# Transformer stack: layer norm, attention, rotary attention and feed-forward blocks

A Trainium2 kernel in raw Bass, and a series of changes to it. Each change is traced through the code, then its result is given.

The kernel keeps the activations `x` in SBUF and passes normalised, transposed features through DRAM scratch to the attention stages, splitting operands into high and low parts so that three products stand for one. Each attention body `t` covers two head pairs, that is four groups of 512 queries, in four windows `u` of four steps `b`; projection, scores, row sums and output projection of different groups overlap. PE runs the matmuls, ACT the exponentials and the PSUM copies, DVE the maxima and residual adds, Pool the weight splits, sums and scaling, and SP most of the transfers. The PSUM tile `ps_t` has two halves: half 0 takes the query and key projections, half 1 the value projections, row sums and output projections in turn. Counting semaphores, most with thresholds from `due`, order the engines; `live` drops work outside the valid range in the warm-up and final bodies.

## The inputs

The reference program's inputs, by name, type and shape:

~~~text
L0_attn_a_x: float32 [4, 1024, 256]
L0_attn_a_kernel: float32 [3, 16, 256, 64]
L0_attn_a_WO: float32 [1, 1024, 256]
L0_attn_b_w_down_q: float32 [128, 256]
L0_attn_b_w_down_kv: float32 [128, 256]
L0_attn_b_w_up_q: float32 [1024, 128]
L0_attn_b_w_up_k: float32 [1024, 128]
L0_attn_b_w_up_v: float32 [1024, 128]
L0_attn_b_w_out: float32 [256, 1024]
L0_attn_b_ln_scale: float32 [256]
L0_attn_b_ln_bias: float32 [256]
L0_ffn_w1: float32 [256, 1024]
L0_ffn_b1: float32 [1024]
L0_ffn_w2: float32 [1024, 256]
L0_ffn_b2: float32 [256]
~~~

## The kernel

This version passes the check below. Parts that the changes do not touch are left out, as marked.

~~~python
from contextlib import ExitStack
import numpy as np
import concourse.bass as bass
from concourse import mybir
F32 = mybir.dt.float32
F32R = mybir.dt.float32r
ACT = mybir.ActivationFunctionType
ALU = mybir.AluOpType
AX_X = mybir.AxisListType.X
P = 128
B, S, E = 4, 1024, 256
H, D = 16, 64
FF = 1024
TILES = B * S // P
BLOCK = 512
BLOCKS = B * S // BLOCK
BT = BLOCK // P
EC = E // P
FC = FF // P
KT = S // P
HALVES = S // BLOCK
EPS = 1e-5
PAIRS = H // 2
NPAIR = B * PAIRS
NGROUP = NPAIR * HALVES
BODIES = NPAIR // 2
assert B % 2 == 0 and PAIRS % 2 == 0 and KT == 8 and HALVES == 2
def due(t, per_body, c):
    value = t * per_body + c
    return max(value, 0) if isinstance(value, int) else value
def live(t, per_body, c, total):
    return not isinstance(t, int) or 0 <= per_body * t + c < total
def tile_of(tensor, index, count=1):
    return tensor[:, bass.ds(index, count), :].rearrange("p a b -> p (a b)")
def pool_round(pool, hi, src, zero):
    return pool.tensor_tensor(hi, src, zero[:].to_broadcast(list(src.shape)), ALU.add)
def split3(w_hi, w_lo):
    return (w_hi, 0), (w_lo, 0), (w_hi, 1)
class BlockNorm:
    def __init__(self, nc, ctx, name, consts):
        sb = lambda n, shape: ctx.enter_context(nc.sbuf_tensor(f"{name}_{n}", shape, F32))
        sem = lambda n: ctx.enter_context(nc.semaphore(f"{name}_{n}"))
        self.consts = consts
        self.parts = sb("parts", [P, BT, 2, 3])
        self.both, self.diff, self.sq = sb("both", [P, BT, 3]), sb("diff", [P, BT]), sb("sq", [P, BT])
        self.var = sb("var", [P, BT])
        self.ve, self.rstd, self.shift = sb("ve", [P, BT]), sb("rstd", [P, BT]), sb("shift", [P, BT])
        self.s_stats, self.s_rstd, self.s_shift = sem("s_stats"), sem("s_rstd"), sem("s_shift")
        self.s_var = sem("s_var")
    def stats(self, dve, t, c, src):
        for j in range(BT):
            dve.bn_stats(self.parts[:, j, :, :].rearrange("p a b -> p (a b)"), src(j)).then_inc(self.s_stats, 1)
        even, odd = self.parts[:, :, 0, :], self.parts[:, :, 1, :]
        dve.wait_ge(self.s_stats, due(t, 2 * BT, BT * (c + 1)))
# ... lines 55 to 57 left out
        dve.scalar_tensor_tensor(self.sq[:], self.diff[:], 0.25, self.diff[:],
                                 ALU.mult, ALU.mult).then_inc(self.s_var, 1)
        dve.wait_ge(self.s_var, due(t, 8, 4 * c + 3))
        dve.scalar_tensor_tensor(self.var[:], self.both[:, :, 2], 1.0 / E, self.sq[:],
                                 ALU.mult, ALU.add).then_inc(self.s_var, 1)
    def power(self, pool, t, c):
        zero, eps, minus_half = self.consts
        pool.wait_ge(self.s_var, due(t, 8, 4 * (c + 1)))
        pool.tensor_tensor(self.ve[:], self.var[:], eps[:].to_broadcast([P, BT]), ALU.add).then_inc(self.s_rstd, 1)
        pool.wait_ge(self.s_rstd, due(t, 4, 2 * c + 1))
        pool.tensor_tensor(self.rstd[:], self.ve[:], minus_half[:].to_broadcast([P, BT]), ALU.pow).then_inc(self.s_rstd, 1)
    def shifts(self, dve, t, c):
        dve.wait_ge(self.s_rstd, due(t, 4, 2 * c + 2))
        dve.scalar_tensor_tensor(self.shift[:], self.both[:, :, 1], -0.5, self.rstd[:],
                                 ALU.mult, ALU.mult).then_inc(self.s_shift, 1)
        dve.wait_ge(self.s_shift, due(t, 2, c + 1))
    def apply(self, dve, j, dst, src):
        return dve.tensor_scalar(dst, src, self.rstd[:, j:j + 1], self.shift[:, j:j + 1], ALU.mult, ALU.add)
def run_bodies(eng, window, bodies, ahead):
    if ahead:
        window(eng, -1, 1)
    for u in range(2):
        window(eng, 0, u)
    with eng.Fori(1, bodies - 1) as t:
        for u in range(2):
            window(eng, t, u)
    for u in range(2):
        window(eng, bodies - 1, u)
    window(eng, bodies, 0)
def transpose_block(pe, dst, h, ident, done):
    for c in range(EC):
        for j in range(BT):
            mm = pe.transpose(dst[:, c, j * P:(j + 1) * P], h[:, j, c * P:(c + 1) * P], ident[:])
        mm.then_inc(done, 1)
def store_block(eng, scratch, t, c, src, done):
    u = c % 2
    eng.dma_start(scratch[t + c // 2, :, :, u * BLOCK:(u + 1) * BLOCK].bitcast(F32),
                 src.bitcast(F32)).then_inc(done, 16)
def load_ahead(sp, scratch, ahead):
    feat, s_feat = ahead
    sp.dma_start(feat[:].bitcast(F32), scratch[0].bitcast(F32)).then_inc(s_feat, 16)
def features_a(nc, x_in, x, ident, consts, scratch, ahead):
    with ExitStack() as ctx:
        sb = lambda n, shape, dt=F32: ctx.enter_context(nc.sbuf_tensor(f"fa_{n}", shape, dt))
        sem = lambda n: ctx.enter_context(nc.semaphore(f"fa_{n}"))
# ... lines 103 to 105 left out
        ps = ctx.enter_context(nc.psum_tensor("fa_ps", [P, 2, EC, BLOCK], F32))
# ... lines 107 to 109 left out
        def dve_window(dve, t, u):
            if live(t, 2, u, BLOCKS):
                dve.wait_ge(s_x[u], due(t, 16, 16))
                dve.tensor_copy(h[:, u, :, :], x[:, bass.ds(t * 2 * BT + u * BT, BT), :]).then_inc(s_h, 1)
                dve.wait_ge(s_h, due(t, 2 * (BT + 1), (BT + 1) * u + 1))
# ... lines 115 to 121 left out
        def lo(dve, t, c):
            for k in range(EC):
                dve.wait_ge(s_hi, due(t, 2 * EC, EC * c + k + 1))
                dve.tensor_tensor(hT[:, c % 2, 2 * k + 1, :], ps[:, c % 2, k, :],
                                  hT[:, c % 2, 2 * k, :].bitcast(F32), ALU.subtract).then_inc(s_lo, 1)
        def pool_window(pool, t, u):
            if live(t, 2, u, BLOCKS):
                norm.power(pool, t, u)
        def pe_window(pe, t, u):
            if live(t, 2, u, BLOCKS):
                pe.wait_ge(s_h, due(t, 2 * (BT + 1), (BT + 1) * (u + 1)))
                pe.wait_ge(s_lo, due(t, 2 * EC, EC * (u - 1)))
                transpose_block(pe, ps[:, u, :, :], h[:, u, :, :], ident, s_t)
        def act_window(act, t, u):
            if live(t, 2, u, BLOCKS):
                act.wait_ge(s_out[u], due(t, 16, 0))
                for k in range(EC):
                    act.wait_ge(s_t, due(t, 2 * EC, EC * u + k + 1))
                    act.activation(hT[:, u, 2 * k, :], ps[:, u, k, :], ACT.Copy).then_inc(s_hi, 1)
            if live(t, 2, u - 1, BLOCKS):
                act.wait_ge(s_lo, due(t, 2 * EC, EC * u))
                store_block(act, scratch, t, u - 1, hT[:, (u - 1) % 2, :, :], s_out[(u - 1) % 2])
        def sp_window(sp, t, u):
            if live(t, 2, u, BLOCKS):
                sp.wait_ge(s_x[u], due(t, 16, 0))
                sp.dma_start(x[:, bass.ds(t * 2 * BT + u * BT, BT), :],
                             tiles[:, bass.ds(t * 2 * BT + u * BT, BT), :]).then_inc(s_x[u], 16)
        block = ctx.enter_context(nc.Block())
        @block.sync
        def _(sp):
            run_bodies(sp, sp_window, BLOCKS // 2, False)
            for s in s_out:
                sp.wait_ge(s, 16)
            load_ahead(sp, scratch, ahead)
        @block.gpsimd
        def _(pool):
            run_bodies(pool, pool_window, BLOCKS // 2, False)
        @block.vector
        def _(dve):
            run_bodies(dve, dve_window, BLOCKS // 2, False)
        @block.scalar
        def _(act):
            run_bodies(act, act_window, BLOCKS // 2, False)
            for s in s_out:
                act.wait_ge(s, 16 * BLOCKS // 2)
        @block.tensor
        def _(pe):
            run_bodies(pe, pe_window, BLOCKS // 2, False)
def ffn(nc, name, x, ident, consts, w1, b1, w2, b2, out=None, inner=None):
    with ExitStack() as ctx:
        sb = lambda n, shape, dt=F32: ctx.enter_context(nc.sbuf_tensor(f"{name}_{n}", shape, dt))
        psum = lambda n, shape: ctx.enter_context(nc.psum_tensor(f"{name}_{n}", shape, F32))
        sem = lambda n: ctx.enter_context(nc.semaphore(f"{name}_{n}"))
        LAG, GR = 3, 4
        CHUNKS = BLOCKS * FC
# ... lines 177 to 206 left out
        def x_tile(t, c, j):
            return tile_of(x, t * 2 * BT + c * BT + j)
        def w1_products(pe, t, c):
# ... lines 210 to 215 left out
            for i, (k, w, part) in enumerate(prods):
                mm = pe.matmul(pf[:, c % 2, :], w[:, k, cols], hT[:, b % 2, 2 * k + part, :],
                               start=i == 0, stop=i == len(prods) - 1)
            mm.then_inc(s_f, 1)
        def w2_products(pe, t, c):
            f, b = c % FC, c // FC
# ... lines 222 to 224 left out
            for j in range(BT):
# ... lines 226 to 228 left out
                for i, (a, w) in enumerate(((gh, w2h), (gh, w2l), (gl, w2h))):
                    mm = pe.matmul(py[:, j, 0:E], a[:, c % GR, rows], w[:, f, :],
                                   start=f == 0 and i == 0, stop=f == FC - 1 and i == 2)
            mm.then_inc(s_y, 1)
        def pe_window(pe, t, u):
            for s in range(FC):
                c = FC * u + s
                if live(t, 2 * FC, c, CHUNKS):
                    w1_products(pe, t, c)
                if live(t, 2 * FC, c - LAG, CHUNKS):
                    w2_products(pe, t, c - LAG)
                if s == 0 and inner is not None and live(t, 2, u - 2, BLOCKS):
                    if isinstance(t, int) and t == 1 and u == 0:
                        pe.wait_ge(s_wds, 2)
                    pe.wait_ge(s_h2lo, due(t, 2 * EC, EC * (u - 1)))
                    pe.wait_ge(s_hf, due(t, 2 * EC, EC * (u - 1)))
                    for which in range(2):
                        prods = [(k, w, part) for k in range(EC) for w, part in split3(wdh, wdl)]
                        for i, (k, w, part) in enumerate(prods):
                            mm = pe.matmul(pt[:, which, :], w[:, k, which, :], h2T[:, 2 * k + part, :],
                                           start=i == 0, stop=i == len(prods) - 1)
                        mm.then_inc(s_c, 1)
                if s == 2 and live(t, 2, u + 1, BLOCKS):
                    pe.wait_ge(s_h, due(t, 2 * BT, BT * (u + 2)))
                    if inner is not None:
                        pe.wait_ge(s_clo, due(t, 4, 2 * (u - 1)))
                    pe.wait_ge(s_lo, due(t, 2 * EC, EC * (u + 1)))
                    transpose_block(pe, pt, h, ident, s_t)
                if s == 6 and inner is not None and live(t, 2, u - 1, BLOCKS):
                    pe.wait_ge(s_h2, due(t, 2 * BT, BT * u))
                    if live(t, 2, u + 1, BLOCKS):
                        pe.wait_ge(s_lo, due(t, 2 * EC, EC * (u + 2)))
                    else:
                        pe.wait_ge(s_clo, due(t, 4, 2 * (u - 1)))
                    transpose_block(pe, pt, h2, ident, s_t2)
        def act_window(act, t, u):
            for s in range(FC):
                c = FC * u + s
                if live(t, 2 * FC, c, CHUNKS):
                    f = c % FC
                    act.wait_ge(s_f, due(t, 2 * FC, c + 1))
                    act.wait_ge(s_gl, due(t, 2 * FC, c - GR + 1))
                    act.activation(g[:, c % GR, :], pf[:, c % 2, :], ACT.Gelu,
                                   bias=b1s[:, f:f + 1]).then_inc(s_g, 1)
                    act.wait_ge(s_g, due(t, 2 * FC, c + 1))
                    act.wait_ge(s_y, due(t, 2 * FC, c - GR + 1))
                    act.activation(gh[:, c % GR, :], g[:, c % GR, :], ACT.Copy).then_inc(s_gh, 1)
                if s == 1 and inner is not None and live(t, 2, u - 2, BLOCKS):
                    act.wait_ge(s_out, due(t, 32, 16 * (u - 2)))
                    for which in range(2):
                        act.wait_ge(s_c, due(t, 4, 2 * (u - 2) + which + 1))
                        act.activation(cT[:, 2 * which, :], pt[:, which, :], ACT.Copy).then_inc(s_chi, 1)
                if s == 2 and live(t, 2, u + 1, BLOCKS):
                    act.wait_ge(s_f, due(t, 2 * FC, FC * u))
                    for k in range(EC):
                        act.wait_ge(s_t, due(t, 2 * EC, EC * (u + 1) + k + 1))
                        act.activation(hT[:, (u + 1) % 2, 2 * k, :], pt[:, k, :], ACT.Copy).then_inc(s_hi, 1)
                if s == 6 and inner is not None and live(t, 2, u - 1, BLOCKS):
                    for k in range(EC):
                        act.wait_ge(s_t2, due(t, 2 * EC, EC * (u - 1) + k + 1))
                        act.wait_ge(s_h2lo, due(t, 2 * EC, EC * (u - 2) + k + 1))
                        act.activation(hf[:, k, :], pt[:, k, :], ACT.Identity, bias=affine[:, EC + k:EC + k + 1],
                                       scale=affine[:, k:k + 1]).then_inc(s_hf, 1)
                    for k in range(EC):
                        act.wait_ge(s_hf, due(t, 2 * EC, EC * (u - 1) + k + 1))
                        act.wait_ge(s_c, due(t, 4, 2 * (u - 1)))
                        act.activation(h2T[:, 2 * k, :], hf[:, k, :], ACT.Copy).then_inc(s_h2hi, 1)
        def dve_window(dve, t, u):
            for s in range(FC):
# ... lines 298 to 310 left out
                if s == 1 and inner is not None and live(t, 2, u - 2, BLOCKS):
                    for which in range(2):
                        dve.wait_ge(s_chi, due(t, 4, 2 * (u - 2) + which + 1))
                        dve.tensor_tensor(cT[:, 2 * which + 1, :], pt[:, which, :],
                                          cT[:, 2 * which, :].bitcast(F32), ALU.subtract).then_inc(s_clo, 1)
                if s == 3 and live(t, 2, u + 1, BLOCKS):
                    for k in range(EC):
# ... lines 318 to 365 left out
        def sp_window(sp, t, u):
            if out is not None and live(t, 2, u - 1, BLOCKS):
                tiles = out.rearrange("(n p) e -> p n e", p=P)
                sp.wait_ge(s_xa, due(t, 2 * BT, BT * u))
                sp.dma_start(tiles[:, bass.ds(t * 2 * BT + (u - 1) * BT, BT), :], xnew[:]).then_inc(s_res, 16)
            if inner is not None and live(t, 2, u - 2, BLOCKS):
                sp.wait_ge(s_clo, due(t, 4, 2 * (u - 1)))
                store_block(sp, scratch, t, u - 2, cT[:], s_out)
# ... lines 374 to 391 left out
        def halves(w):
            n = w.shape[1] // 2
            return [w[:, i * n:(i + 1) * n, :].rearrange("p a b -> p (a b)") for i in range(2)]
# ... lines 395 to 406 left out
        def _(act):
            act_window(act, -1, 1)
            for s, hi, raw in ((s_w[0], w1h, w1r), (s_w[1], w2h, w2r)):
                act.wait_ge(s, 16)
                for a, b in zip(halves(hi), halves(raw)):
                    act.activation(a, b, ACT.Copy).then_inc(s_whi, 1)
            act.wait_ge(s_bias, 32)
            if inner is not None:
# ... lines 415 to 431 left out
        def _(pe):
            pe_window(pe, -1, 1)
            pe.wait_ge(s_wlo, 2)
            run_bodies(pe, pe_window, BLOCKS // 2, False)
            if inner is not None:
                pe_window(pe, BLOCKS // 2, 1)
def attention(nc, name, x, scratch, ahead, w_qk, w_v, w_out, zero, scale, rope):
    with ExitStack() as ctx:
        sb = lambda n, shape, dt=F32: ctx.enter_context(nc.sbuf_tensor(f"{name}_{n}", shape, dt))
        psum = lambda n, shape: ctx.enter_context(nc.psum_tensor(f"{name}_{n}", shape, F32))
        sem = lambda n: ctx.enter_context(nc.semaphore(f"{name}_{n}"))
        WC, VC = w_qk.shape[2] // 2, w_v.shape[2]
        VW = 2 * P
# ... lines 445 to 479 left out
        SD = 16 * 6
        def units(u, b):
            return {1: 2 * u + 7, 3: 2 * u + 8}.get(b)
        def converted(u, b):
            return {0: 2 * u + 6, 2: 2 * u + 7}.get(b)
        def v_units(u, b):
            return {(2, 0): 4, (2, 2): 5, (3, 0): 6, (3, 2): 7}.get((u, b))
        def maxima(pe, t, c):
            g, qi, head = c // 8, (c % 8) // 2, c % 2
            pair, slot = g // 2, g % 4
            if c % 8 == 0:
                if g % 2 == 0:
                    for half in range(2):
                        pe.wait_ge(s_stack[half], due(t, 2 * SD, SD * (pair + 1)))
                pe.wait_ge(s_stack[2 + g % 2], due(t, 2 * SD, SD * (pair + 1)))
            pe.wait_ge(s_red, due(t, 32, c))
            for half in range(2):
                mm = pe.matmul(ps_x[:, half, :], q1[:, slot, head, qi:BLOCK:BT],
                               k1[:, pair % 2, head, half * BLOCK:(half + 1) * BLOCK], start=True, stop=True)
            mm.then_inc(s_m, 1)
        def scores(pe, t, u, b):
            par, slot = (u // 2) % 2, u % 4
            if b == 0:
                pe.wait_ge(s_shift, due(t, 128, 32 * (u + 1)))
            for i in range(4):
# ... lines 505 to 509 left out
                pe.matmul(ps_s[:, i % 3, :], k2[:, par, head, keys], q2[:, slot, head, :],
                          start=False, stop=True).then_inc(s_s, 1)
        def values(pe, t, w, b):
            par = (w // 2) % 2
            pe.wait_ge(s_exp, due(t, 64, 16 * w + 4 * (b + 1)))
            if b == 0:
                pe.wait_ge(s_oraw, due(t, 4, w))
                if par == 1:
                    pe.wait_ge(s_vmove, due(t, 1, w // 4 + 1))
            if par == 0:
                pe.wait_ge(s_v, due(t, 8, 8 * (w // 4) + 2 * (b + 1)))
            for i in range(2):
                kt = 2 * b + i
                for head in (i, 1 - i):
                    rows = slice(D * head, D * (head + 1))
                    mm = pe.matmul(ps_o[rows, :], v[:, par, kt, rows], p[:, b, i, head * BLOCK:(head + 1) * BLOCK],
                                   start=kt == 0, stop=kt == KT - 1)
                    if i == 1:
                        mm.then_inc(s_pv, 1)
        def row_sums(pe, t, u):
            g = u - 1
            pe.wait_ge(s_sum, due(t, 28, 7 * (g + 1)))
            pe.wait_ge(s_x, due(t, 8, 2 * (u - 2)))
            if u in (2, 3) and live(t, 1, 1, BODIES):
                pe.wait_ge(s_v, due(t, 8, 8 + 4 * (u - 1)))
            for head in range(2):
                pe.matmul(ps_t[D * head:D * (head + 1), 1, :], ones[:], rs[:, g % 2, head * BLOCK:(head + 1) * BLOCK],
                          start=True, stop=True).then_inc(s_r, 1)
        def out_project(pe, t, u, g, half):
            par = (g // 2) % 2
            pe.wait_ge(s_norm, due(t, 4, g + 1))
            pe.wait_ge(s_wor, due(t, 32, 16 * (g // 2 + 1)))
            pe.wait_ge(s_x, due(t, 8, 2 * g + half))
            if half == 0 and live(t, 4, g + 1, NGROUP):
                pe.wait_ge(s_rb, due(t, 4, g + 2))
            if half == 1 and u in (2, 3) and live(t, 1, 1, BODIES):
                pe.wait_ge(s_v, due(t, 8, 8 + 4 * (u - 2) + 2))
            for i in range(2):
                qi = 2 * half + i
                mm = pe.matmul(ps_t[:, 1, i * E:(i + 1) * E], o[:, g % 4, qi * P:(qi + 1) * P], wo[:, par, :],
                               start=True, stop=True)
            mm.then_inc(s_o, 1)
        def project_qk(pe, t, u, n):
            pair, which, half = n // 4, (n % 4) // 2, n % 2
            if n % 4 == 0:
                pe.wait_ge(s_feat, due(t, 16, 16 * (pair // 2 + 1)))
                pe.wait_ge(s_wk, due(t, 4, 2 * (pair + 1)))
            if n % 4 == 2:
                pe.wait_ge(s_wq, due(t, 4, 2 * (pair + 1)))
            if rope is None:
                pe.wait_ge(s_nat_l, due(t, 8, n))
            else:
                pe.wait_ge(s_turn, due(t, 32, 4 * n - 1))
            w_h, w_l = (wk_h, wk_l) if which == 0 else (wq_h, wq_l)
            if rope is not None:
                blocks = [(0, 2 - 2 * which)]
            else:
                blocks = [(c, 2 * c) for c in range(EC)]
            cols = slice(half * BLOCK, (half + 1) * BLOCK)
            prods = [(wb, fb, w, f) for wb, fb in blocks for w, f in ((w_h, 0), (w_h, 1), (w_l, 0))]
            for i, (wb, fb, w, f) in enumerate(prods):
                mm = pe.matmul(ps_t[:, 0, :], w[:, wb * P:(wb + 1) * P], feat[:, fb + f, cols],
                               start=i == 0, stop=i == len(prods) - 1)
            mm.then_inc(s_unit, 1)
        def project_v(pe, t, u, n):
            if n % 4 == 0:
                pe.wait_ge(s_feat, due(t, 16, 32))
                pe.wait_ge(s_wv, due(t, 2, 2 * 2))
            pe.wait_ge(s_v, due(t, 8, 2 * n))
            pe.wait_ge(s_x, due(t, 8, 2 * (u - 3) + 1 + n % 2))
            pe.wait_ge(s_rb, due(t, 4, u - 1))
            blocks = [(0, 2)] if rope is not None else [(c, 2 * c) for c in range(EC)]
            prods = [(wb, fb, w, f) for wb, fb in blocks for w, f in ((wv_h, 0), (wv_h, 1), (wv_l, 0))]
            for i in range(2):
                kt = 2 * (n % 4) + i
                for m, (wb, fb, w, f) in enumerate(prods):
                    mm = pe.matmul(ps_t[:, 1, i * VW:(i + 1) * VW], feat[:, fb + f, kt * P:(kt + 1) * P],
                                   w[:, wb * VW:(wb + 1) * VW], start=m == 0, stop=m == len(prods) - 1)
            mm.then_inc(s_vp, 1)
        def pe_window(pe, t, u):
            for b in range(4):
                c = 8 * (u + 1) + 2 * b + 1
                if live(t, 32, c, 8 * NGROUP):
                    maxima(pe, t, c)
                if live(t, 4, u, NGROUP):
                    scores(pe, t, u, b)
                if live(t, 32, c + 1, 8 * NGROUP):
                    maxima(pe, t, c + 1)
                n = v_units(u, b)
                if n is not None and live(t, 1, 1, BODIES):
                    project_v(pe, t, u, n)
                n = units(u, b)
                if n is not None and live(t, 8, n, 4 * NPAIR):
                    project_qk(pe, t, u, n)
                if b == 1 and live(t, 4, u - 3, NGROUP):
                    out_project(pe, t, u, u - 3, 1)
                if b == 3 and live(t, 4, u - 2, NGROUP):
                    out_project(pe, t, u, u - 2, 0)
                w, bb = (u, b - 1) if b else (u - 1, 3)
                if live(t, 4, w, NGROUP):
                    values(pe, t, w, bb)
                if b == 2 and live(t, 4, u - 1, NGROUP):
                    row_sums(pe, t, u)
        def convert_hi(act, t, n):
            half, which = n % 2, (n % 4) // 2
            if rope is None:
                act.wait_ge(s_unit, due(t, 8, n + 1))
            else:
                act.wait_ge(s_turn, due(t, 32, 4 * (n + 1)))
            act.wait_ge(s_stack[(n + 2) % 4], due(t, 2 * SD, SD * ((n - 2) // 4 + 1)))
            act.activation(nat_h[:, half, :], ps_t[:, 0, :] if rope is None else rot[:], ACT.Copy,
                           scale=scale if which == 1 else 1.0).then_inc(s_nat_h, 1)
        def keep_v(act, t, n):
            act.wait_ge(s_vp, due(t, 4, n + 1))
            act.wait_ge(s_vmove, due(t, 1, n // 4))
            act.wait_ge(s_pv, due(t, 32, 32 * (n // 4) - 16))
            j = n % 4
            src = ps_t[:, 1, :].rearrange("p (a b) -> p a b", b=VW)
            act.activation(v[:, 0, 2 * j:2 * j + 2, :], src[:, :, 0:P], ACT.Copy).then_inc(s_v, 1)
            act.activation(v_next[:, 2 * j:2 * j + 2, :], src[:, :, P:VW], ACT.Copy).then_inc(s_v, 1)
        def act_window(act, t, u):
            for b in range(4):
                if b == 1 and live(t, 4, u - 1, NGROUP):
                    act.wait_ge(s_pv, due(t, 32, 8 * u))
                    act.wait_ge(s_o, due(t, 8, 2 * (u - 4)))
                    act.activation(o[:, (u - 1) % 4, :], ps_o[:], ACT.Copy).then_inc(s_oraw, 1)
                if b == 1 and u in (2, 3) and live(t, 1, 1, BODIES):
                    keep_v(act, t, 2 * u)
                if b == 3 and live(t, 4, u - 1, NGROUP):
                    act.wait_ge(s_r, due(t, 8, 2 * u))
                    act.wait_ge(s_rinv, due(t, 128, 32 * (u - 1)))
                    act.activation(rb[:], ps_t[:, 1, :], ACT.Copy).then_inc(s_rb, 1)
                if (u, b) == (0, 2) and live(t, 1, 0, BODIES):
                    if live(t, 1, 1, BODIES):
                        act.wait_ge(s_unit, due(t, 8, 8))
                        act.dma_start(feat[:].bitcast(F32), scratch[(t + 1) // (PAIRS // 2)].bitcast(F32)
                                      ).then_inc(s_feat, 16)
                    act.wait_ge(s_v, due(t, 8, 8))
                    act.wait_ge(s_pv, due(t, 32, 0))
                    act.activation(v[:, 1, :, :], v_next[:], ACT.Copy).then_inc(s_vmove, 1)
                if live(t, 4, u, NGROUP):
                    act.wait_ge(s_pv, due(t, 32, 8 * (u - 1) + 2 * (b + 1)))
                    act.wait_ge(s_sum, due(t, 28, 7 * (u - 1) + 2 * b + 1))
                    for i in range(4):
                        act.wait_ge(s_s, due(t, 64, 16 * u + 4 * b + i + 1))
                        act.activation(p[:, b, i // 2, (i % 2) * BLOCK:(i % 2 + 1) * BLOCK], ps_s[:, i % 3, :],
                                       ACT.Exp).then_inc(s_exp, 1)
                if b == 2 and u in (2, 3) and live(t, 1, 1, BODIES):
                    keep_v(act, t, 2 * u + 1)
                n = converted(u, b)
                if n is not None and live(t, 8, n, 4 * NPAIR):
                    convert_hi(act, t, n)
        def reduce(dve, t, c):
            g, qi, head = c // 8, (c % 8) // 2, c % 2
            dve.wait_ge(s_m, due(t, 32, c + 1))
            if c % 8 == 0:
                dve.wait_ge(s_shift, due(t, 128, 32 * (g - 1)))
            dve.reduce_max(nmax[:, g % 2, head, qi:qi + 1], ps_x[:].rearrange("p a b -> p (a b)"), AX_X,
                           negate=True).then_inc(s_red, 1)
        def rotate_odd(dve, t, n):
            cols = slice((n % 2) * BLOCK, (n % 2 + 1) * BLOCK)
            dve.wait_ge(s_unit, due(t, 8, n + 1))
            dve.wait_ge(s_turn, due(t, 32, 4 * n))
            dve.tensor_tensor(turn[0:D, :], ps_t[D:P, 0, :], sin_t[D:P, cols], ALU.mult).then_inc(s_turn, 1)
            dve.tensor_tensor(turn[D:P, :], ps_t[0:D, 0, :], sin_t[0:D, cols], ALU.mult).then_inc(s_turn, 1)
        def rotate_even(dve, t, n):
            cols = slice((n % 2) * BLOCK, (n % 2 + 1) * BLOCK)
            dve.wait_ge(s_nat_l, due(t, 8, n))
            dve.tensor_tensor(rot[:], ps_t[:, 0, :], cos_t[:, cols], ALU.mult).then_inc(s_turn, 1)
            dve.wait_ge(s_turn, due(t, 32, 4 * n + 3))
            dve.tensor_tensor(rot[:], rot[:], turn[:], ALU.add).then_inc(s_turn, 1)
        def convert_lo(dve, t, n):
            half, which = n % 2, (n % 4) // 2
            dve.wait_ge(s_nat_h, due(t, 8, n + 1))
            dve.scalar_tensor_tensor(nat_l[:, half, :], ps_t[:, 0, :] if rope is None else rot[:],
                                     scale if which == 1 else 1.0, nat_h[:, half, :].bitcast(F32),
                                     ALU.mult, ALU.subtract).then_inc(s_nat_l, 1)
        def add_out(dve, t, g, half):
            dve.wait_ge(s_o, due(t, 8, 2 * g + half + 1))
            body = t + g // 4
            xs = tile_of(x, (body // (PAIRS // 2)) * KT + 4 * (g % 2) + 2 * half, 2)
            dve.tensor_tensor(xs, xs, ps_t[:, 1, :], ALU.add).then_inc(s_x, 1)
        def dve_window(dve, t, u):
            for b in range(4):
# ... lines 694 to 700 left out
                if b == 0 and live(t, 4, u - 2, NGROUP):
                    dve.wait_ge(s_rq, due(t, 128, 32 * (u - 1)))
                    dve.wait_ge(s_row, due(t, 128, 32 * (u - 2)))
                    dve.reciprocal(rqi[:], rq[:]).then_inc(s_recip, 1)
                if converting and rope is not None:
                    rotate_odd(dve, t, n)
# ... lines 707 to 710 left out
                if converting:
                    convert_lo(dve, t, n)
        def split(pool, t, raw, hi, lo, s_raw, s_used, used, s_split, pair, per_body):
            pool.wait_ge(s_raw, due(t, 16 * per_body, 16 * (pair + 1)))
            pool.wait_ge(s_used, used)
            pool_round(pool, hi[:], raw[:], zero).then_inc(s_split, 1)
            pool.wait_ge(s_split, due(t, 2 * per_body, 2 * pair + 1))
            pool.tensor_tensor(lo[:], raw[:], hi[:].bitcast(F32), ALU.subtract).then_inc(s_split, 1)
        def pool_window(pool, t, u):
            for b in range(4):
                w, bb = (u, b - 1) if b else (u - 1, 3)
                if live(t, 4, w, NGROUP):
                    pool.wait_ge(s_exp, due(t, 64, 16 * w + 4 * (bb + 1)))
                    out = rs[:, w % 2, :]
                    if bb == 0:
                        pool.wait_ge(s_r, due(t, 8, 2 * (w - 1)))
                        pool.tensor_tensor(out, p[:, 0, 0, :], p[:, 0, 1, :], ALU.add).then_inc(s_sum, 1)
                    else:
                        for i in range(2):
                            pool.wait_ge(s_sum, due(t, 28, 7 * w + 2 * bb - 1 + i))
                            pool.tensor_tensor(out, out, p[:, bb, i, :], ALU.add).then_inc(s_sum, 1)
                if b == 2 and live(t, 4, u - 2, NGROUP):
                    g = u - 2
                    pool.wait_ge(s_rinv, due(t, 128, 32 * (g + 1)))
                    pool.wait_ge(s_oraw, due(t, 4, g + 1))
                    pool.tensor_tensor(o[:, g % 4, :], o[:, g % 4, :], rinv[:], ALU.mult).then_inc(s_norm, 1)
                if b == 1 and u == 1 and live(t, 1, 1, BODIES):
                    split(pool, t, wv_r, wv_h, wv_l, s_wvr, s_vp, due(t, 4, 4), s_wv, 1, 1)
                if b == 2 and u % 2 == 1 and live(t, 2, (u + 5) // 2, NPAIR):
                    pair = (u + 5) // 2
                    split(pool, t, wk_r, wk_h, wk_l, s_wkr, s_unit, due(t, 8, 4 * pair - 2), s_wk, pair, 2)
                if b == 2 and u % 2 == 0 and live(t, 2, 2 + u // 2, NPAIR):
                    pair = 2 + u // 2
                    split(pool, t, wq_r, wq_h, wq_l, s_wqr, s_unit, due(t, 8, 4 * pair), s_wq, pair, 2)
        def source_of(t, pair):
            return ((t + pair // 2) % (PAIRS // 2)) * 2 + pair % 2
        def stack(sp, n):
            pair, which, half = n // 4, (n % 4) // 2, n % 2
            for head in range(2):
                rows = slice(D * head, D * (head + 1)) if rope is None else slice(head, P, 2)
                hi, lo = nat_h[rows, half, :].bitcast(F32), nat_l[rows, half, :].bitcast(F32)
                if which == 0:
                    cols = slice(half * BLOCK, (half + 1) * BLOCK)
                    places = ((k1[0:D, pair % 2, head, cols], hi), (k1[D:P, pair % 2, head, cols], lo),
                              (k2[D:P, pair % 2, head, cols], hi))
                else:
                    slot = (2 * pair + half) % 4
                    places = ((q1[0:D, slot, head, :], hi), (q1[D:P, slot, head, :], hi),
                              (q2[D:P, slot, head, :], lo))
                for dst, src in places:
                    sp.dma_start(dst.bitcast(F32), src).then_inc(s_stack[n % 4], 16)
        def spread(sp, head):
            sp.dma_start(rinv[D * head:D * (head + 1), :],
                         rb[D * head:D * head + 1, :].unsqueeze(1).to_broadcast([1, D, BLOCK])).then_inc(s_rinv, 16)
        def shift(sp, g, head):
            sp.dma_start(q2[0:1, g % 4, head, :].rearrange("o (p a) -> o p a", a=BT).bitcast(F32),
                         nmax[:, g % 2, head, :].bitcast(F32)).then_inc(s_shift, 16)
        def sp_window(sp, t, u):
            n = 2 * u + 6
            if live(t, 4, u - 2, NGROUP):
                sp.wait_ge(s_recip, due(t, 4, u - 1))
                sp.dma_start(rb[0:1, :].rearrange("o (p a) -> o p a", a=BT), rqi[:, 0, :]).then_inc(s_row, 16)
                sp.wait_ge(s_norm, due(t, 4, u - 2))
                sp.dma_start(rb[D:D + 1, :].rearrange("o (p a) -> o p a", a=BT), rqi[:, 1, :]).then_inc(s_row, 16)
            if u % 2 == 0 and live(t, 8, n, 4 * NPAIR):
                sp.wait_ge(s_nat_l, due(t, 8, n + 1))
                stack(sp, n)
            if live(t, 4, u - 2, NGROUP):
                sp.wait_ge(s_row, due(t, 128, 32 * (u - 1)))
                spread(sp, 0)
            if u % 2 == 1 and live(t, 2, (u + 5) // 2, NPAIR):
                sp.wait_ge(s_wq, due(t, 4, u + 5))
            if live(t, 4, u - 2, NGROUP):
                spread(sp, 1)
            if u % 2 == 1 and live(t, 2, (u + 5) // 2, NPAIR):
                sp.dma_start(wq_r[:], w_qk[source_of(t, (u + 5) // 2), :, 0:WC]).then_inc(s_wqr, 16)
            if u % 2 == 1 and live(t, 2, u // 2, NPAIR):
                source = source_of(t, u // 2)
                sp.wait_ge(s_o, due(t, 8, 2 * (u - 1) - 4))
                sp.dma_start(wo[:, (u // 2) % 2, :], w_out[source]).then_inc(s_wor, 16)
            if u % 2 == 0 and live(t, 2, 3 + u // 2, NPAIR):
                source = source_of(t, 3 + u // 2)
                sp.wait_ge(s_wk, due(t, 4, u + 6))
                sp.dma_start(wk_r[:], w_qk[source, :, WC:2 * WC]).then_inc(s_wkr, 16)
            if u == 2 and live(t, 1, 2, BODIES):
                source = (t + 2) % (PAIRS // 2)
                sp.wait_ge(s_wv, due(t, 2, 4))
                sp.dma_start(wv_r[:], w_v[source]).then_inc(s_wvr, 16)
            if live(t, 4, u - 1, NGROUP):
                sp.wait_ge(s_rb, due(t, 4, u))
                for head in range(2):
                    sp.dma_start(rq[:, head, :], rb[D * head:D * head + 1, :].rearrange("o (p a) -> o p a", a=BT)
                                 ).then_inc(s_rq, 16)
            if u % 2 == 0 and live(t, 8, n + 1, 4 * NPAIR):
                sp.wait_ge(s_nat_l, due(t, 8, n + 2))
                stack(sp, n + 1)
            if live(t, 4, u + 1, NGROUP):
                sp.wait_ge(s_red, due(t, 32, 8 * (u + 2)))
                shift(sp, u + 1, 0)
            if u % 2 == 1 and live(t, 8, n, 4 * NPAIR):
                sp.wait_ge(s_nat_l, due(t, 8, n + 2))
            if live(t, 4, u + 1, NGROUP):
                shift(sp, u + 1, 1)
            if u % 2 == 1 and live(t, 4, u, NGROUP):
                sp.wait_ge(s_s, due(t, 64, 16 * (u + 1)))
            if u % 2 == 1 and live(t, 8, n, 4 * NPAIR):
                stack(sp, n)
                stack(sp, n + 1)
# ... lines 819 to 832 left out
        def _(sp):
            sp.dma_start(wk_r[:], w_qk[0, :, WC:2 * WC]).then_inc(s_wkr, 16)
            sp.dma_start(wq_r[:], w_qk[0, :, 0:WC]).then_inc(s_wqr, 16)
            sp.dma_start(wv_r[:], w_v[0]).then_inc(s_wvr, 16)
            if rope is not None:
                sp.dma_start(cos_t[:], rope[0]).then_inc(s_tab, 16)
                sp.dma_start(sin_t[:], rope[1]).then_inc(s_tab, 16)
            sp.wait_ge(s_init, 5)
            run(sp, sp_window)
        @block.gpsimd
        def _(pool):
            split(pool, 0, wk_r, wk_h, wk_l, s_wkr, s_unit, 0, s_wk, 0, 2)
            pool.memset(ones[:], 1.0).then_inc(s_init, 1)
            pool.memset(k2[0:D, :, :, :].bitcast(F32), 0.0).then_inc(s_init, 1)
            pool.memset(q2[0:D, :, :, :].bitcast(F32), 0.0).then_inc(s_init, 1)
            pool.wait_ge(s_init, 3)
            pool.memset(k2[0:1, :, :, :].bitcast(F32), 1.0).then_inc(s_init, 2)
            run(pool, pool_window)
        @block.vector
        def _(dve):
            if rope is not None:
                dve.wait_ge(s_tab, 32)
            run(dve, dve_window)
        @block.scalar
        def _(act):
            run(act, act_window)
        @block.tensor
        def _(pe):
            pe.wait_ge(s_init, 5)
            run(pe, pe_window)
def hybrid_stack(nc, x_in, wa_qk, wa_v, wa_out, wb_down, ln_affine, wb_qk, wb_v, wb_out, rope, w1, b1, w2, b2, out):
    feat_a = nc.dram_tensor("feat_a", [B, P, 4, S], F32R).ap()
    feat_b = nc.dram_tensor("feat_b", [B, P, 4, S], F32R).ap()
    with ExitStack() as ctx:
        feat = ctx.enter_context(nc.sbuf_tensor("feat", [P, 4, S], F32R))
        ahead_a, ahead_b = ((feat, ctx.enter_context(nc.semaphore(n))) for n in ("s_feat_a", "s_feat_b"))
        x = ctx.enter_context(nc.sbuf_tensor("x", [P, TILES, E], F32))
        ident = ctx.enter_context(nc.sbuf_tensor("ident", [P, P], F32))
        zero, eps, minus_half = (ctx.enter_context(nc.sbuf_tensor(n, [P, 1], F32))
                                 for n in ("zero", "eps", "minus_half"))
        s_id = ctx.enter_context(nc.semaphore("s_id"))
        with nc.Block() as block:
            @block.gpsimd
            def _(pool):
                pool.memset(ident[:], 0.0).then_inc(s_id, 1)
                pool.wait_ge(s_id, 1)
                pool.affine_select(out=ident[:], in_=ident[:], compare_op=ALU.not_equal, fill=1.0, base=0,
                                   pattern=[[-1, P]], channel_multiplier=1).then_inc(s_id, 1)
                for tile, value in ((zero, 0.0), (eps, EPS), (minus_half, -0.5)):
                    pool.memset(tile[:], value).then_inc(s_id, 1)
                pool.wait_ge(s_id, 5)
# ... lines 884 to 889 left out
def rope_order():
    row = np.arange(P)
    odd, dim, head = row // D, (row % D) // 2, row % 2
    return head * D + 2 * dim + odd
def rope_tables():
    inv_freq = 1.0 / 10000.0 ** (np.arange(0, D, 2, dtype=np.float32) / D)
    freqs = np.outer(np.arange(S, dtype=np.float32), inv_freq)
    cos = np.concatenate([np.cos(freqs), np.cos(freqs)], -1)[:, ::2]
    sin = np.concatenate([np.sin(freqs), np.sin(freqs)], -1)[:, ::2]
    row = np.arange(P)
    sign = np.where(row < D, 1.0, -1.0).astype(np.float32)
    pick = (row % D) // 2
    return np.ascontiguousarray(np.stack([cos.T[pick], sin.T[pick] * sign[:, None]]).astype(np.float32))
def kernel(**inputs):
# ... lines 904 to 925 left out
    aps = {k: nc.dram_tensor(k, a.shape, mybir.dt.from_np(a.dtype), kind="ExternalInput").ap()
           for k, a in arrays.items()}
    out = nc.dram_tensor("out", (B * S, E), F32, kind="ExternalOutput").ap()
# ... lines 929 to 932 left out
~~~

## The check

Each version is built for the chip and then run in the instruction-level simulator with its race detector on. The run must end, and the outputs must be finite and agree with the reference within bounds. A version can fail by a data race (a PSUM bank conflict among them), a semaphore race, a deadlock, NaN or inf, wrong values, a read of memory that it has not written, or a refusal by the build. The simulator fills memory that was never written with NaN and refuses most reads of bytes that still belong to an earlier tile.

## Change 1, to the kernel above

This one passes the check and is taken as given; some later changes start from it.

~~~diff
--- before.py
+++ after.py
@@ -530,8 +530,8 @@
             g = u - 1
             pe.wait_ge(s_sum, due(t, 28, 7 * (g + 1)))
             pe.wait_ge(s_x, due(t, 8, 2 * (u - 2)))
-            if u in (2, 3) and live(t, 1, 1, BODIES):
-                pe.wait_ge(s_v, due(t, 8, 8 + 4 * (u - 1)))
+            if u in (2, 3):
+                pe.wait_ge(s_v, due(t, 8, 8 + 4 * (u - 1)) if live(t, 1, 1, BODIES) else 0)
             for head in range(2):
                 pe.matmul(ps_t[D * head:D * (head + 1), 1, :], ones[:], rs[:, g % 2, head * BLOCK:(head + 1) * BLOCK],
                           start=True, stop=True).then_inc(s_r, 1)
~~~

## Change 2, on top of change 1

~~~diff
--- before.py
+++ after.py
@@ -575,7 +575,6 @@
             if n % 4 == 0:
                 pe.wait_ge(s_feat, due(t, 16, 32))
                 pe.wait_ge(s_wv, due(t, 2, 2 * 2))
-            pe.wait_ge(s_v, due(t, 8, 2 * n))
             pe.wait_ge(s_x, due(t, 8, 2 * (u - 3) + 1 + n % 2))
             pe.wait_ge(s_rb, due(t, 4, u - 1))
             blocks = [(0, 2)] if rope is not None else [(c, 2 * c) for c in range(EC)]
@@ -605,9 +604,10 @@
                     out_project(pe, t, u, u - 3, 1)
                 if b == 3 and live(t, 4, u - 2, NGROUP):
                     out_project(pe, t, u, u - 2, 0)
-                w, bb = (u, b - 1) if b else (u - 1, 3)
-                if live(t, 4, w, NGROUP):
-                    values(pe, t, w, bb)
+                w = {0: u - 1, 2: u}.get(b)
+                if w is not None and live(t, 4, w, NGROUP):
+                    values(pe, t, w, 2 - b)
+                    values(pe, t, w, 3 - b)
                 if b == 2 and live(t, 4, u - 1, NGROUP):
                     row_sums(pe, t, u)
         def convert_hi(act, t, n):
~~~

The change removes the `s_v` wait from `project_v` and issues `values` in pairs, at `b == 0` and `b == 2`, instead of one per step. Two things are to be checked: whether in every body, the first included, some remaining wait holds `project_v` until `keep_v` has read `ps_t[:, 1, :]`, and whether the paired `values` calls form no cycle with the `s_pv` waits in `act_window`.

`project_v` fills `ps_t[:, 1, :]` with unit 4 at `b == 0` of window 2 and unit 5 at `b == 2`; `keep_v` reads unit 4 with two copies at ACT's `b == 1`. For unit 5 the remaining thresholds are `due(t, 8, 0)` on `s_x` and `due(t, 4, 1)` on `s_rb`. In body -1, which supplies the values of group 0, both are 0. `out_project` and `row_sums`, which wait on `s_v`, are not live there.

Between the two units PE issues `project_qk` for unit 11. With `rope is None` it waits for `s_nat_l` at 3, which follows `convert_hi` of unit 10. ACT runs that at the end of `b == 0`, ahead of `keep_v`, so it says nothing about the copies. "PSUM — Partial Sum Buffer" in the Trainium skill states that a PE write and a ScalarE read in one bank and quadrant collide. Unit 5's first matmul can meet the copy into `v_next`.

The paired `values` calls are not live in body -1. Later, the pair at `b == 0` needs the previous window's exponentials and at most `s_v` counts from the body before, and the pair at `b == 2` needs nothing later than ACT's step 1, so they close no cycle. The race on `ps_t` decides.

Verdict: it fails with a data race.

Result: the version failed with a data race.

~~~text
PsumBankConflict: PSUM bank conflict (core 0): PE WRITE(a_ps_t) and the earlier Activation READ(a_ps_t) both use PSUM bank 6, partitions 0-31, and nothing orders them: the earlier instruction is Activation instruction #29 and engine PE is only synchronized with Activation instructions through #27. Two engines may not access one 2048-byte PSUM bank within the same 32-partition quadrant at the same time, reads included and whether or not their bytes overlap (here partitions 0-127 on Activation and 0-127 on PE): the bank is one single-ported RAM per partition and the hardware does not arbitrate. On trn2 the NEFF runs to completion and NRT reports TRAINIUM_NC_ERROR_TYPE_PSUM_COLLISION (NRT_EXEC_COMPLETED_WITH_ERR, code 1004), a colliding read can return corrupted data and a colliding Activation or DVE write is mostly dropped; measured for every pairing of a PE write, an Activation read or write and a DVE read or write in one block, clean across quadrants and across banks. Order the two with a semaphore wait, or put them on different banks. (neuron-cc's scheduler fences such pairs, in a pass concourse does not run; Tile serializes the accesses to each PSUM bank.)
[cut]
~~~

## Change 3, on top of change 1

~~~diff
--- before.py
+++ after.py
@@ -605,9 +605,10 @@
                     out_project(pe, t, u, u - 3, 1)
                 if b == 3 and live(t, 4, u - 2, NGROUP):
                     out_project(pe, t, u, u - 2, 0)
-                w, bb = (u, b - 1) if b else (u - 1, 3)
-                if live(t, 4, w, NGROUP):
-                    values(pe, t, w, bb)
+                w = {0: u - 1, 2: u}.get(b)
+                if w is not None and live(t, 4, w, NGROUP):
+                    values(pe, t, w, 2 - b)
+                    values(pe, t, w, 3 - b)
                 if b == 2 and live(t, 4, u - 1, NGROUP):
                     row_sums(pe, t, u)
         def convert_hi(act, t, n):
~~~

The change issues `values` in pairs in `pe_window`, blocks 2 and 3 of the previous group at `b == 0` and blocks 0 and 1 of the current group at `b == 2`. Two things are to be checked: whether each group's four blocks still run once and in order into `ps_o`, and whether the `s_exp`, `s_oraw` and `s_v` waits in `values` form no cycle with the `s_pv` waits in `act_window`.

At `b == 0` `w` is `u - 1` and the calls take blocks 2 and 3; at `b == 2` `w` is `u` and they take blocks 0 and 1; at steps 1 and 3 `.get(b)` gives None. A group thus gets `kt` 0 to 3 in its own window and 4 to 7 in the next, with `start` at 0 and `stop` at 7. Group 63 closes in window 0 of body 16, where 4 * 16 - 1 = 63 is live. All four blocks run once and in order, and `s_pv` gains 2 per block.

In window `u`, ACT's exponential at step `b` waits for block `b` of group `u - 1`: blocks 0 and 1 were issued in window `u - 1`, 2 and 3 at `b == 0`. The `o` copy at `b == 1` waits for 8u, met by that same pair, which needs window `u - 1`'s exponentials and, for groups 0 and 1, `s_v`. The `b == 2` pair needs the exponentials of steps 0 and 1 and `s_oraw` from that copy, none of which waits for a later pair. `s_v` for groups 0 and 1 comes from body t - 1, `s_vmove` for groups 2 and 3 from window 0, and the 32t + 16 on `s_pv` that `keep_v` awaits is met by window 2's `b == 0` pair. Every wait points backwards, so there is no cycle.

Verdict: it passes the check.

Result: the version passed the check.

## Change 4, to the kernel above

~~~diff
--- before.py
+++ after.py
@@ -733,15 +733,15 @@
                     g = u - 2
                     pool.wait_ge(s_rinv, due(t, 128, 32 * (g + 1)))
                     pool.wait_ge(s_oraw, due(t, 4, g + 1))
-                    pool.tensor_tensor(o[:, g % 4, :], o[:, g % 4, :], rinv[:], ALU.mult).then_inc(s_norm, 1)
-                if b == 1 and u == 1 and live(t, 1, 1, BODIES):
-                    split(pool, t, wv_r, wv_h, wv_l, s_wvr, s_vp, due(t, 4, 4), s_wv, 1, 1)
-                if b == 2 and u % 2 == 1 and live(t, 2, (u + 5) // 2, NPAIR):
-                    pair = (u + 5) // 2
-                    split(pool, t, wk_r, wk_h, wk_l, s_wkr, s_unit, due(t, 8, 4 * pair - 2), s_wk, pair, 2)
-                if b == 2 and u % 2 == 0 and live(t, 2, 2 + u // 2, NPAIR):
+                    pool.tensor_tensor(o[:, g % 2, :], o[:, g % 2, :], rinv[:], ALU.mult).then_inc(s_norm, 1)
+                if b == 1:
                     pair = 2 + u // 2
-                    split(pool, t, wq_r, wq_h, wq_l, s_wqr, s_unit, due(t, 8, 4 * pair), s_wq, pair, 2)
+                    if u % 2 == 0 and live(t, 2, pair, NPAIR):
+                        split(pool, t, wk_r, wk_h, wk_l, s_wkr, s_unit, due(t, 8, 4 * pair - 2), s_wk, pair, 2)
+                    if u % 2 == 1 and live(t, 2, pair, NPAIR):
+                        split(pool, t, wq_r, wq_h, wq_l, s_wqr, s_unit, due(t, 8, 4 * pair), s_wq, pair, 2)
+                    if u == 1 and live(t, 1, 1, BODIES):
+                        split(pool, t, wv_r, wv_h, wv_l, s_wvr, s_vp, due(t, 4, 4), s_wv, 1, 1)
         def source_of(t, pair):
             return ((t + pair // 2) % (PAIRS // 2)) * 2 + pair % 2
         def stack(sp, n):
@@ -759,6 +759,16 @@
                               (q2[D:P, slot, head, :], lo))
                 for dst, src in places:
                     sp.dma_start(dst.bitcast(F32), src).then_inc(s_stack[n % 4], 16)
+        def sums_to_rows(sp, t, g):
+            sp.wait_ge(s_rb, due(t, 4, g + 1))
+            for head in range(2):
+                sp.dma_start(rq[:, head, :], rb[D * head:D * head + 1, :].rearrange("o (p a) -> o p a", a=BT)
+                             ).then_inc(s_rq, 16)
+        def sums_to_row(sp, t, g):
+            sp.wait_ge(s_recip, due(t, 4, g + 1))
+            sp.dma_start(rb[0:1, :].rearrange("o (p a) -> o p a", a=BT), rqi[:, 0, :]).then_inc(s_row, 16)
+            sp.wait_ge(s_norm, due(t, 4, g))
+            sp.dma_start(rb[D:D + 1, :].rearrange("o (p a) -> o p a", a=BT), rqi[:, 1, :]).then_inc(s_row, 16)
         def spread(sp, head):
             sp.dma_start(rinv[D * head:D * (head + 1), :],
                          rb[D * head:D * head + 1, :].unsqueeze(1).to_broadcast([1, D, BLOCK])).then_inc(s_rinv, 16)
@@ -768,29 +778,21 @@
         def sp_window(sp, t, u):
             n = 2 * u + 6
             if live(t, 4, u - 2, NGROUP):
-                sp.wait_ge(s_recip, due(t, 4, u - 1))
-                sp.dma_start(rb[0:1, :].rearrange("o (p a) -> o p a", a=BT), rqi[:, 0, :]).then_inc(s_row, 16)
-                sp.wait_ge(s_norm, due(t, 4, u - 2))
-                sp.dma_start(rb[D:D + 1, :].rearrange("o (p a) -> o p a", a=BT), rqi[:, 1, :]).then_inc(s_row, 16)
-            if u % 2 == 0 and live(t, 8, n, 4 * NPAIR):
-                sp.wait_ge(s_nat_l, due(t, 8, n + 1))
-                stack(sp, n)
-            if live(t, 4, u - 2, NGROUP):
                 sp.wait_ge(s_row, due(t, 128, 32 * (u - 1)))
                 spread(sp, 0)
-            if u % 2 == 1 and live(t, 2, (u + 5) // 2, NPAIR):
-                sp.wait_ge(s_wq, due(t, 4, u + 5))
+            if u % 2 == 0 and live(t, 2, 2 + u // 2, NPAIR):
+                sp.wait_ge(s_wq, due(t, 4, 4 + u))
             if live(t, 4, u - 2, NGROUP):
                 spread(sp, 1)
+            if u % 2 == 0 and live(t, 2, 2 + u // 2, NPAIR):
+                sp.dma_start(wq_r[:], w_qk[source_of(t, 2 + u // 2), :, 0:WC]).then_inc(s_wqr, 16)
+            if u % 2 == 0 and live(t, 2, u // 2, NPAIR):
+                source = source_of(t, u // 2)
+                sp.wait_ge(s_o, due(t, 8, 2 * u - 4))
+                sp.dma_start(wo[:, (u // 2) % 2, :], w_out[source]).then_inc(s_wor, 16)
             if u % 2 == 1 and live(t, 2, (u + 5) // 2, NPAIR):
-                sp.dma_start(wq_r[:], w_qk[source_of(t, (u + 5) // 2), :, 0:WC]).then_inc(s_wqr, 16)
-            if u % 2 == 1 and live(t, 2, u // 2, NPAIR):
-                source = source_of(t, u // 2)
-                sp.wait_ge(s_o, due(t, 8, 2 * (u - 1) - 4))
-                sp.dma_start(wo[:, (u // 2) % 2, :], w_out[source]).then_inc(s_wor, 16)
-            if u % 2 == 0 and live(t, 2, 3 + u // 2, NPAIR):
-                source = source_of(t, 3 + u // 2)
-                sp.wait_ge(s_wk, due(t, 4, u + 6))
+                source = source_of(t, (u + 5) // 2)
+                sp.wait_ge(s_wk, due(t, 4, u + 5))
                 sp.dma_start(wk_r[:], w_qk[source, :, WC:2 * WC]).then_inc(s_wkr, 16)
             if u == 2 and live(t, 1, 2, BODIES):
                 source = (t + 2) % (PAIRS // 2)
~~~

The change moves the weight splits in `pool_window`, indexes `o` there by `g % 2`, reorders `sp_window`, and puts the row-sum transfers into the helpers `sums_to_rows` and `sums_to_row`. Two things are to be checked: whether `pool_window` scales the slot of `o` that `act_window` writes and `out_project` reads, and whether every count of `s_row` and `s_stack` that is waited for is raised by an issued DMA.

`act_window` writes `o[:, (u - 1) % 4, :]` and `out_project` reads `o[:, g % 4, :]`, while `pool_window` now scales `o[:, g % 2, :]`: for group 2 that is slot 0, not 2.

In `sp_window` the DMAs raising `s_row` move into `sums_to_row`, which the diff defines but never calls, though the wait before `spread` still asks for 32 at `t = 0`, `u = 2`. The even-window `stack(sp, n)`, which raises `s_stack[2]`, goes too. `maxima` first needs that count in window 2 of body -1. These faults come after window 0 of that body.

There the moved split decides. The Pool block splits pair 0 of `wk` before `run`, taking `s_wk` through 1 and 2. At `t = -1`, `u = 0`, `pair = 2 + u // 2` makes `live(t, 2, pair, NPAIR)` true for pair 0 again. `pool_round` rewrites `wk_h`; the wait before the subtraction asks for -4 + 5 = 1, long reached. The subtraction reads `wk_h` unordered with the rewrite. The extra counts also satisfy `project_qk`'s threshold of 4 for pair 1 too early.

Verdict: it fails with a data race.

Result: the version failed with a data race.

~~~text
RaceCondition: Single-core race (core 0)
READ(a_wk_h) without proper synchronization with prior op WRITE(a_wk_h) which is Pool instruction #34, but this READ is only synchronized with Pool instructions through #32.
Prior Instruction I-966 :  PL TensorTensor wait:S[a_s_unit]>=0 out=[dt.float32r@a_wk_h_set:[[256, 128], [1, 256]]] in=[dt.float32@a_wk_r_set:[[256, 128], [1, 256]], dt.float32@zero_set:[[1, 128], [0, 256]]] op=AluOpType.add  update:S[a_s_wk]++1
Current Instruction I-968 :  PL TensorTensor wait:S[a_s_wk]>=1 out=[dt.float32r@a_wk_l_set:[[256, 128], [1, 256]]] in=[dt.float32@a_wk_r_set:[[256, 128], [1, 256]], dt.float32@a_wk_h_set:[[256, 128], [1, 256]]] op=AluOpType.subtract  update:S[a_s_wk]++1
~~~

## Change 5, to the kernel above

~~~diff
--- before.py
+++ after.py
@@ -539,27 +539,27 @@
             par = (g // 2) % 2
             pe.wait_ge(s_norm, due(t, 4, g + 1))
             pe.wait_ge(s_wor, due(t, 32, 16 * (g // 2 + 1)))
-            pe.wait_ge(s_x, due(t, 8, 2 * g + half))
-            if half == 0 and live(t, 4, g + 1, NGROUP):
-                pe.wait_ge(s_rb, due(t, 4, g + 2))
-            if half == 1 and u in (2, 3) and live(t, 1, 1, BODIES):
-                pe.wait_ge(s_v, due(t, 8, 8 + 4 * (u - 2) + 2))
+            if half == 0:
+                pe.wait_ge(s_rb, due(t, 4, g + 2 if live(t, 4, g + 1, NGROUP) else g + 1))
+            else:
+                pe.wait_ge(s_x, due(t, 8, 2 * g + 1))
             for i in range(2):
                 qi = 2 * half + i
-                mm = pe.matmul(ps_t[:, 1, i * E:(i + 1) * E], o[:, g % 4, qi * P:(qi + 1) * P], wo[:, par, :],
+                mm = pe.matmul(ps_t[:, 1, i * E:(i + 1) * E], o[:, g % 2, qi * P:(qi + 1) * P], wo[:, par, :],
                                start=True, stop=True)
             mm.then_inc(s_o, 1)
         def project_qk(pe, t, u, n):
             pair, which, half = n // 4, (n % 4) // 2, n % 2
-            if n % 4 == 0:
+            if which == 0 and half == 0:
                 pe.wait_ge(s_feat, due(t, 16, 16 * (pair // 2 + 1)))
                 pe.wait_ge(s_wk, due(t, 4, 2 * (pair + 1)))
-            if n % 4 == 2:
+            if which == 1 and half == 0:
                 pe.wait_ge(s_wq, due(t, 4, 2 * (pair + 1)))
-            if rope is None:
-                pe.wait_ge(s_nat_l, due(t, 8, n))
-            else:
-                pe.wait_ge(s_turn, due(t, 32, 4 * n - 1))
+            pe.wait_ge(s_nat_l, due(t, 8, n))
+            if u == 3 and half == 0:
+                pe.wait_ge(s_v, due(t, 8, 8 + 4))
+            if u == 0 and half == 0:
+                pe.wait_ge(s_v, due(t, 8, 8))
             w_h, w_l = (wk_h, wk_l) if which == 0 else (wq_h, wq_l)
             if rope is not None:
                 blocks = [(0, 2 - 2 * which)]
@@ -573,17 +573,17 @@
             mm.then_inc(s_unit, 1)
         def project_v(pe, t, u, n):
             if n % 4 == 0:
-                pe.wait_ge(s_feat, due(t, 16, 32))
                 pe.wait_ge(s_wv, due(t, 2, 2 * 2))
-            pe.wait_ge(s_v, due(t, 8, 2 * n))
-            pe.wait_ge(s_x, due(t, 8, 2 * (u - 3) + 1 + n % 2))
-            pe.wait_ge(s_rb, due(t, 4, u - 1))
+            if n % 2 == 0:
+                pe.wait_ge(s_nat_l, due(t, 8, 2 * u + 8))
+            else:
+                pe.wait_ge(s_v, due(t, 8, 2 * n))
             blocks = [(0, 2)] if rope is not None else [(c, 2 * c) for c in range(EC)]
             prods = [(wb, fb, w, f) for wb, fb in blocks for w, f in ((wv_h, 0), (wv_h, 1), (wv_l, 0))]
             for i in range(2):
                 kt = 2 * (n % 4) + i
                 for m, (wb, fb, w, f) in enumerate(prods):
-                    mm = pe.matmul(ps_t[:, 1, i * VW:(i + 1) * VW], feat[:, fb + f, kt * P:(kt + 1) * P],
+                    mm = pe.matmul(ps_t[:, 0, i * VW:(i + 1) * VW], feat[:, fb + f, kt * P:(kt + 1) * P],
                                    w[:, wb * VW:(wb + 1) * VW], start=m == 0, stop=m == len(prods) - 1)
             mm.then_inc(s_vp, 1)
         def pe_window(pe, t, u):
~~~

The change rewrites the waits of `out_project`, `project_qk` and `project_v`, reads `o` by `g % 2`, and has `project_v` write `ps_t[:, 0, :]`. Two things are to be checked: whether the `s_nat_l` count that `project_v` awaits comes only from units `pe_window` has issued earlier, and whether the `ps_t` half and `o` slot used here match those of `keep_v`, `act_window` and `pool_window`.

`project_v` issues unit 4 at `b == 0` of window 2, where the new wait on `s_nat_l` is `due(t, 8, 12)`: 4 in body -1. `convert_lo` raises `s_nat_l` once per unit. `units` places unit 8 in window 0 and units 9 and 10 in window 1, three live ones. The fourth, unit 11, stands at `b == 1` of window 2, behind `project_v` in PE's program.

The circle closes so. PE holds at unit 4 of `project_v` with `s_nat_l` at 3. The fourth count needs `convert_lo` of unit 11, for which DVE waits on `s_nat_h` at 4. That count comes from `convert_hi` of unit 11 at ACT's `b == 2`, behind `keep_v` at `b == 1`. `keep_v` waits for `s_vp` at 1, which the held `project_v` would raise. `s_unit` also stays at 3.

At the second place `project_v` writes `ps_t[:, 0, :]` while `keep_v` reads `ps_t[:, 1, :]`, and `out_project` reads `o[:, g % 2, :]` where ACT and Pool use `% 4`. Neither mismatch is reached: `keep_v` is still waiting, and no `out_project` is live in body -1.

Verdict: it deadlocks.

Result: the version deadlocked.

~~~text
DeadlockException: Deadlock detected!
simulate(): machine quiescent with 43 timeline(s) still parked — deadlock:
  core 0 I-1075: parked on SemWait { wait: SyncWait { sync_type: semaphore, id: 124, ant_name: Some("a_s_unit"), wait_mode: sem_ge_imm, wait_value: Some(4), wait_reg: None }, receive_overhead_ns: 35 }
  core 0 I-1077: parked on DeviceAcquire { device: Engine { engine: Pool, component: WAIT_STAGE }, role: OTHER, parts: DeviceParts { mask: 65535, mode: 0 } }
  core 0 I-1079: parked on DeviceAcquire { device: Engine { engine: Pool, component: WAIT_STAGE }, role: OTHER, parts: DeviceParts { mask: 65535, mode: 0 } }
  core 0 I-1539: parked on SemWait { wait: SyncWait { sync_type: semaphore, id: 125, ant_name: Some("a_s_nat_h"), wait_mode: sem_ge_imm, wait_value: Some(4), wait_reg: None }, receive_overhead_ns: 7 }
[cut]
~~~

## Change 6, to the kernel above

~~~diff
--- before.py
+++ after.py
@@ -624,29 +624,28 @@
             act.wait_ge(s_vmove, due(t, 1, n // 4))
             act.wait_ge(s_pv, due(t, 32, 32 * (n // 4) - 16))
             j = n % 4
-            src = ps_t[:, 1, :].rearrange("p (a b) -> p a b", b=VW)
+            src = ps_t[:, 0, :].rearrange("p (a b) -> p a b", b=VW)
             act.activation(v[:, 0, 2 * j:2 * j + 2, :], src[:, :, 0:P], ACT.Copy).then_inc(s_v, 1)
             act.activation(v_next[:, 2 * j:2 * j + 2, :], src[:, :, P:VW], ACT.Copy).then_inc(s_v, 1)
         def act_window(act, t, u):
             for b in range(4):
-                if b == 1 and live(t, 4, u - 1, NGROUP):
-                    act.wait_ge(s_pv, due(t, 32, 8 * u))
-                    act.wait_ge(s_o, due(t, 8, 2 * (u - 4)))
-                    act.activation(o[:, (u - 1) % 4, :], ps_o[:], ACT.Copy).then_inc(s_oraw, 1)
-                if b == 1 and u in (2, 3) and live(t, 1, 1, BODIES):
-                    keep_v(act, t, 2 * u)
-                if b == 3 and live(t, 4, u - 1, NGROUP):
-                    act.wait_ge(s_r, due(t, 8, 2 * u))
-                    act.wait_ge(s_rinv, due(t, 128, 32 * (u - 1)))
-                    act.activation(rb[:], ps_t[:, 1, :], ACT.Copy).then_inc(s_rb, 1)
+                n = units(u, b - 1)
+                converting = n is not None and live(t, 8, n, 4 * NPAIR)
+                if converting and rope is None:
+                    convert_hi(act, t, n)
+                n = {(2, 3): 4, (3, 0): 5, (3, 3): 6}.get((u, b))
+                if n is not None and live(t, 1, 1, BODIES):
+                    keep_v(act, t, n)
+                if (u, b) == (0, 0) and live(t, 1, 0, BODIES):
+                    keep_v(act, t, 3)
                 if (u, b) == (0, 2) and live(t, 1, 0, BODIES):
-                    if live(t, 1, 1, BODIES):
-                        act.wait_ge(s_unit, due(t, 8, 8))
-                        act.dma_start(feat[:].bitcast(F32), scratch[(t + 1) // (PAIRS // 2)].bitcast(F32)
-                                      ).then_inc(s_feat, 16)
                     act.wait_ge(s_v, due(t, 8, 8))
                     act.wait_ge(s_pv, due(t, 32, 0))
                     act.activation(v[:, 1, :, :], v_next[:], ACT.Copy).then_inc(s_vmove, 1)
+                if b == 0 and live(t, 4, u - 1, NGROUP):
+                    act.wait_ge(s_pv, due(t, 32, 8 * u))
+                    act.wait_ge(s_o, due(t, 8, 2 * (u - 2)))
+                    act.activation(o[:, (u - 1) % 2, :], ps_o[:], ACT.Copy).then_inc(s_oraw, 1)
                 if live(t, 4, u, NGROUP):
                     act.wait_ge(s_pv, due(t, 32, 8 * (u - 1) + 2 * (b + 1)))
                     act.wait_ge(s_sum, due(t, 28, 7 * (u - 1) + 2 * b + 1))
~~~

The change makes `keep_v` read `ps_t[:, 0, :]` and reorders `act_window`, changing the calls of `keep_v` and `convert_hi`, moving the `o` copy and deleting the `rb` copy and the `feat` load. Two things are to be checked: whether `keep_v` and `convert_hi` run once per unit on the `ps_t` half the PE filled for it, and whether every count of `s_rb` and `s_feat` that other engines await is still raised.

`keep_v` now reads `ps_t[:, 0, :]`, while `project_v` fills `ps_t[:, 1, :]`; its four new calls per body cover each unit, but the old call at `b == 2` of windows 2 and 3 stays, so units 5 and 7 are copied twice. `convert_hi` gains a call at the head of the step with `units(u, b - 1)`, which at `b == 2` is 2u + 7. The call at the end of the step stays, and `converted(u, b)` at `b == 2` is 2u + 7 too. With `rope is None` such a unit is converted twice.

The first live one is unit 9 at `t = -1`, `u = 1`. Both calls write `nat_h[:, 1, :]`. The second waits for `s_unit` at 2, already met for the first, and for `s_stack[3]` at 0, so nothing orders it after the first write. `s_nat_h` also rises twice, so `convert_lo` of unit 10, awaiting 3, may read too early.

At the second place, the deleted `rb` copy raised `s_rb`, which `project_v` awaits at 1 in window 2 of body 0, and the deleted DMA gave `s_feat` the second half of the 32 awaited there. Both waits come a body later than the unordered writes of `nat_h`.

Verdict: it fails with a data race.

Result: the version failed with a data race.

~~~text
RaceCondition: Single-core race (core 0)
WRITE(a_nat_h) without proper synchronization with prior op WRITE(a_nat_h) which is Activation instruction #26, but this WRITE is only synchronized with Activation instructions through #25.
Prior Instruction I-2048 : ACT Activation wait:S[a_s_stack3]>=0 out=[dt.float32r@a_nat_h_set+512:[[1024, 128], [1, 512]]] in=[dt.float32@a_ps_t_set:[[1024, 128], [1, 512]], 0, 1, 0] func=ActivationFunctionType.Copy  update:S[a_s_nat_h]++1
Current Instruction I-2051 : ACT Activation wait:S[a_s_stack3]>=0 out=[dt.float32r@a_nat_h_set+512:[[1024, 128], [1, 512]]] in=[dt.float32@a_ps_t_set:[[1024, 128], [1, 512]], 0, 1, 0] func=ActivationFunctionType.Copy  update:S[a_s_nat_h]++1
~~~
